# A change to a kernel

A Trainium2 kernel in Tile for eight cores. Each change is traced through the code before it is run; then its result is given, and at the end why.

## The inputs

From the reference program:

~~~python
kernel_name = 'mk_sandwich_d1_jaxref_r4_856e08'
~~~

The reference program's inputs, by name, type and shape, before any split over the cores:

~~~text
L0_attn_hidden_states: bfloat16 [4, 1024, 512]
L0_attn_W_in: bfloat16 [512, 2048]
L0_attn_b_in: bfloat16 [2048]
L0_attn_conv_w: bfloat16 [4, 1024]
L0_attn_conv_b: bfloat16 [1024]
L0_attn_W_x: bfloat16 [1024, 160]
L0_attn_W_dt: bfloat16 [128, 1024]
L0_attn_b_dt: bfloat16 [1024]
L0_attn_W_out: bfloat16 [1024, 512]
L0_attn_b_out: bfloat16 [512]
L0_attn_a_log: bfloat16 [1024, 16]
L0_attn_d_param: bfloat16 [1024]
L0_ffn_SU_ug: bfloat16 [512]
L0_ffn_SU_dp: bfloat16 [2048]
L0_ffn_Wscale_ug: bfloat16 [4096]
L0_ffn_Wscale_dp: bfloat16 [512]
L0_ffn_W_up: bfloat16 [2048, 512]
L0_ffn_W_gate: bfloat16 [2048, 512]
L0_ffn_W_down: bfloat16 [512, 2048]
~~~

## The kernel

This version passes the check below.

~~~python
import numpy as np
import ml_dtypes
from concourse import mybir
import concourse.bass as bass
AF = mybir.ActivationFunctionType
ALU = mybir.AluOpType
BF = mybir.dt.bfloat16
F32 = mybir.dt.float32
G = [list(range(8))]
W8 = ("core_a", "core_b", "hbm")
EPS = 1e-5
def input_shard_spec():
    return {
        "L0_attn_conv_w": (None, W8),
        "L0_attn_conv_b": (W8,),
        "L0_attn_W_x": (W8, None),
        "L0_attn_W_dt": (None, W8),
        "L0_attn_b_dt": (W8,),
        "L0_attn_a_log": (W8, None),
        "L0_attn_d_param": (W8,),
        "L0_ffn_W_up": (W8, None),
        "L0_ffn_W_gate": (W8, None),
        "L0_ffn_W_down": (W8, None),
        "L0_ffn_Wscale_dp": (W8,),
    }
def _had(n):
    h = np.array([[1.0]], dtype=np.float32)
    while h.shape[0] < n:
        h = np.block([[h, h], [h, -h]])
    return h
def kernel(tc, ins, outs):
    nc = tc.nc
    out = outs[0]
    I = {k.split("_", 2)[2]: v for k, v in ins.items()}
    x = I["hidden_states"]
    consts = np.zeros((128, 384), dtype=np.float32)
    consts[:, 0:128] = np.eye(128)
    consts[:, 128:256] = _had(128)
    consts[np.arange(128), 256 + np.arange(128) % 64] = 1.0
    consts[:, 320:384] = -consts[:, 256:320]
    table = nc.inline_tensor(consts.astype(ml_dtypes.bfloat16), name="consts")
    H4 = _had(4)
    H16 = _had(16)
    pid = nc.sync.partition_id()
    from contextlib import ExitStack
    with ExitStack() as es:
        cp = es.enter_context(tc.sbuf_pool(name="cp", bufs=1))
        wp = es.enter_context(tc.sbuf_pool(name="wp", bufs=2))
        psm = es.enter_context(tc.psum_pool(name="psm", bufs=2))
        psd = es.enter_context(tc.psum_pool(name="psd", bufs=2))
        psy = es.enter_context(tc.psum_pool(name="psy", bufs=1))
        dp = es.enter_context(tc.tile_pool(name="dp", bufs=2, space=bass.MemoryType.DRAM))
        def misc(name, dt=F32, n=512):
            return psm.tile([128, n], dt, name=name, tag="misc")
        cst = cp.tile([128, 384], BF, name="cst")
        nc.scalar.dma_start(out=cst[:], in_=table[:])
        ident, had, mask = cst[:, 0:128], cst[:, 128:256], cst[:, 256:320]
        xo = cp.tile([128, 4, 512], BF, name="xo")
        for b0, b1 in ((0, 1), (1, 4)):
            for h in range(2):
                nc.sync.dma_start(
                    out=xo[64 * h:64 * h + 64, b0:b1, :],
                    in_=x[b0:b1, bass.ds(pid * 64 + 512 * h, 64), :].rearrange("b q f -> q b f"),
                )
            if b0 == 0:
                wi = cp.tile([128, 4, 256], BF, name="wi")
                bi = cp.tile([128, 2], BF, name="bi")
                for g in range(2):
                    nc.sync.dma_start(
                        out=wi[:, :, 128 * g:128 * g + 128],
                        in_=I["W_in"][:, bass.ds(pid * 128 + 1024 * g, 128)].rearrange("(c p) d -> p c d", p=128),
                    )
                for g in range(2):
                    nc.sync.dma_start(out=bi[:, g:g + 1], in_=I["b_in"][bass.ds(pid * 128 + 1024 * g, 128)].rearrange("(p o) -> p o", o=1))
        wuwd = wp.tile([128, 4096], BF, name="wuwd", tag="og", bufs=1)
        wu = wuwd[:, 0:2048].rearrange("p (i f) -> p i f", i=4)
        wdn = wuwd[0:64, 2048:4096]
        wsd = cp.tile([64, 1], BF, name="wsd")
        nc.scalar.dma_start(out=wdn, in_=I["W_down"][:, :])
        nc.scalar.dma_start(out=wsd[:], in_=I["Wscale_dp"][:].rearrange("(p o) -> p o", o=1))
        vec = cp.tile([128, 7], BF, name="vec")
        nc.scalar.dma_start(out=vec[:, 0:4], in_=I["conv_w"][:, :].rearrange("k d -> d k"))
        for j, k in enumerate(("conv_b", "b_dt", "d_param")):
            nc.scalar.dma_start(out=vec[:, 4 + j:5 + j], in_=I[k][:].rearrange("(p o) -> p o", o=1))
        wx = cp.tile([128, 160], BF, name="wx")
        nc.scalar.dma_start(out=wx[:], in_=I["W_x"][:, :])
        wdt = cp.tile([128, 128], BF, name="wdt")
        nc.sync.dma_start(out=wdt[:], in_=I["W_dt"][:, :])
        alog = cp.tile([128, 16], BF, name="alog")
        nc.sync.dma_start(out=alog[:], in_=I["a_log"][:, :])
        wo = cp.tile([128, 8, 512], BF, name="wo")
        bo = cp.tile([1, 512], BF, name="bo")
        fv = cp.tile([128, 38], BF, name="fv")
        wug = [cp.tile([128, 8, 2, 256], BF, name=f"wug{c}") for c in range(4)]
        def late_loads_1():
            nc.sync.dma_start(out=fv[:, 36:38], in_=I["Wscale_ug"][bass.ds(pid * 256 + 2048, 256)].rearrange("(c p) -> p c", p=128))
            nc.sync.dma_start(out=fv[:, 0:4], in_=I["SU_ug"][:].rearrange("(c p) -> p c", p=128))
            nc.sync.dma_start(out=bo[:], in_=I["b_out"][:].rearrange("(o f) -> o f", o=1))
            for j in range(4):
                nc.sync.dma_start(out=wo[:, 2 * j:2 * j + 2, :], in_=I["W_out"][256 * j:256 * j + 256, :].rearrange("(c p) f -> p c f", p=128))
        def late_loads_2():
            for g, k in enumerate(("W_up", "W_gate")):
                nc.sync.dma_start(out=wu[:, 2 * g:2 * g + 2, :], in_=I[k][:, :].rearrange("(i p) f -> p i f", p=128))
            nc.sync.dma_start(out=fv[:, 4:20], in_=I["SU_dp"][:].rearrange("(c p) -> p c", p=128))
            nc.sync.dma_start(out=fv[:, 20:36], in_=I["Wscale_ug"][0:2048].rearrange("(c p) -> p c", p=128))
        nhalf = cp.tile([128, 4], F32, name="nhalf")
        nc.vector.memset(nhalf[:], -0.5)
        ones = cp.tile([1, 128], BF, name="ones")
        nc.vector.memset(ones[:], 1.0)
        hid = [cp.tile([128, 1027], BF, name=f"hid{i}") for i in range(2)]
        for hh in hid:
            nc.vector.memset(hh[:, 0:3], 0.0)
        pay = cp.tile([128, 256], BF, name="pay")
        nc.vector.memset(pay[:, 128:256], 0.0)
        vecf = cp.tile([128, 7], F32, name="vecf")
        diag = cp.tile([128, 5, 128], BF, name="diag")
        A = cp.tile([128, 16], F32, name="A")
        mean1 = cp.tile([128, 4], F32, name="mean1")
        nmean1 = cp.tile([128, 4], F32, name="nmean1")
        rstd1 = cp.tile([128, 4], F32, name="rstd1")
        S = {}
        W = {}
        def small(name, n=1):
            return wp.tile([128, n], F32, name=name, tag=name)
        def ln1_stats(b0, b1):
            v1 = small("v1", 4)
            for b in range(b0, b1):
                st = small("st", 6)
                mv = small("mv", 2)
                nc.vector.bn_stats(st[:], xo[:, b, :])
                nc.vector.bn_aggr(mv[:], st[:])
                nc.vector.tensor_copy(mean1[:, b:b + 1], mv[:, 0:1])
                nc.vector.tensor_scalar(v1[:, b:b + 1], mv[:, 1:2], EPS, None, ALU.add)
            nc.gpsimd.tensor_tensor(rstd1[:, b0:b1], v1[:, b0:b1], nhalf[:, b0:b1], ALU.pow)
            nc.vector.tensor_scalar(nmean1[:, b0:b1], mean1[:, b0:b1], -1.0, None, ALU.mult)
        def collective(key, outs_, sems=1):
            c = tc.collective(replica_groups=G, shared_outs=[t if isinstance(t, bass.AP) else t[:] for t in outs_], sems=sems, stream=key)
            S[key] = (c, c.__enter__())
            return S[key][1]
        def close(key):
            S.pop(key)[0].__exit__(None, None, None)
        def warm(k):
            pw = misc("pwarm")
            for _ in range(k):
                nc.tensor.matmul(pw[:, 0:384], ident, cst[:], start=True, stop=True)
        def a_norm(b):
            xn = wp.tile([128, 512], BF, name="xn", tag="xn", bufs=1)
            nc.vector.tensor_scalar(xn[:], xo[:, b, :], mean1[:, b:b + 1], rstd1[:, b:b + 1], ALU.subtract, ALU.mult)
            pt = psm.tile([128, 4, 128], BF, name="pt", tag="misc")
            for c in range(4):
                nc.tensor.transpose(pt[:, c, :], xn[:, 128 * c:128 * c + 128], ident)
            xt = wp.tile([128, 4, 128], BF, name="xt", tag="xt", bufs=1)
            nc.scalar.copy(xt[:], pt[:])
            S["xt", b] = xt
        def c1_ready(b):
            if b == 1:
                xg = wug[3][:].rearrange("p r g i -> p (r g i)").rearrange("p (r c q) -> p r c q", r=8, c=4)
            else:
                xg = wp.tile([128, 8, 4, 128], BF, name="xg", tag="xg", bufs=1)[:]
            S["xg", b] = xg
            collective("c1", [xg])
        def c1_go(b):
            cc, xg = S["c1"][1], S["xg", b]
            inc = cc.remote_dma_broadcast_einops(
                xg.rearrange("p r c q -> p r (c q)"), S.pop(("xt", b))[:].rearrange("p c q -> p (c q)"),
                remote_sem=cc.sems[0], repeat="R p f -> S p R f")
            cc.wait_inc(cc.sems[0], inc, acquire=[xg])
            close("c1")
        def a_hid(b):
            hd, xg = hid[b % 2], S["xg", b]
            for h in range(2):
                if h:
                    yield 1
                ph = misc("ph")
                for c in range(4):
                    nc.tensor.matmul(ph[:].rearrange("p (r q) -> p r q", r=8), wi[:, c, 0:128],
                                     xg[:, :, c, 64 * h:64 * h + 64], start=c == 0, stop=c == 3)
                nc.scalar.activation(hd[:, 3 + 512 * h:515 + 512 * h], ph[:], AF.Identity, bias=bi[:, 0:1])
        def a_conv(b):
            hd = hid[b % 2]
            cv = S["cv", b] = wp.tile([128, 8, 2, 64], BF, name="cv", tag="cv")
            pcs = []
            for h in range(2):
                pc = misc("pc")
                for k in range(4):
                    nc.tensor.matmul(pc[:], diag[:, k, :], hd[:, k + 512 * h:k + 512 * h + 512], start=k == 0, stop=k == 3)
                pcs.append(pc)
            yield 1
            for h, pc in enumerate(pcs):
                nc.scalar.activation(cv[:, :, h, :], pc[:].rearrange("p (s q) -> p s q", s=8), AF.Silu, bias=vec[:, 4:5])
        def a_gate(b):
            xg = S.pop(("xg", b))
            sg = S["sg", b] = wp.tile([128, 1024], BF, name="sg", tag="sg")
            for h in range(2):
                pg = misc("pg")
                for c in range(4):
                    nc.tensor.matmul(pg[:].rearrange("p (r q) -> p r q", r=8), wi[:, c, 128:256],
                                     xg[:, :, c, 64 * h:64 * h + 64], start=c == 0, stop=c == 3)
                nc.scalar.activation(sg[:, 512 * h:512 * h + 512], pg[:], AF.Silu, bias=bi[:, 1:2])
        def a_xp(b):
            xp = S["xp", b] = wp.tile([128, 8, 160], BF, name="xp", tag="xp", bufs=1)
            cvr = S["cv", b][:].rearrange("p s h q -> p s (h q)")
            for s0, s1 in ((0, 3), (3, 6), (6, 8)):
                pp = misc("pp")
                for s in range(s0, s1):
                    nc.tensor.matmul(pp[:, 160 * (s - s0):160 * (s - s0) + 160], cvr[:, s, :], wx[:], start=True, stop=True)
                nc.scalar.copy(xp[:, s0:s1, :].rearrange("p s f -> p (s f)"), pp[:, 0:160 * (s1 - s0)])
        def c2_ready(b):
            S["xr", b] = wp.tile([128, 8, 160], BF, name="xr", tag="xr", bufs=1)
            collective("c2", [S["xr", b]])
        def c2_go(b):
            cc, xr = S["c2"][1], S["xr", b]
            inc = cc.remote_dma_broadcast_einops(xr[:], S.pop(("xp", b))[:], remote_sem=cc.sems[0], rearrange="R p S f -> S p R f")
            cc.wait_inc(cc.sems[0], inc, acquire=[xr[:]])
            close("c2")
        def a_red(b):
            xr = S.pop(("xr", b))
            pr = misc("pr")
            for r in range(8):
                nc.tensor.matmul(pr[:, 0:128], xr[:, r, 0:128], ident, start=r == 0, stop=r == 7)
            for r in range(8):
                nc.tensor.matmul(pr[0:16, 128:256], xr[:, r, 144:160], ident, start=r == 0, stop=r == 7)
            for r in range(8):
                nc.tensor.matmul(pr[:, 256:272], ident, xr[:, r, 128:144], start=r == 0, stop=r == 7)
            yield 1
            nc.scalar.copy(pay[:, 0:128], pr[:, 0:128])
            nc.scalar.copy(pay[0:16, 128:256], pr[0:16, 128:256])
            bd = S["bd", b] = wp.tile([128, 16, 64], BF, name="bd", tag="xp", bufs=1)
            nc.vector.tensor_tensor(bd[:], pr[:, 256:272, None].to_broadcast([128, 16, 64]),
                                    mask[:, None, :].to_broadcast([128, 16, 64]), ALU.mult)
        def c3a_ready(b):
            S["pyg", b] = wp.tile([128, 8, 256], BF, name="pyg", tag="pyg", bufs=1)
            collective("c3a", [S["pyg", b]])
        def c3a_go(b):
            cc, pyg = S["c3a"][1], S["pyg", b]
            inc = cc.remote_dma_broadcast_einops(pyg[:], pay[:], remote_sem=cc.sems[0], repeat="R p f -> S p R f")
            cc.wait_inc(cc.sems[0], inc, acquire=[pyg[:]])
            close("c3a")
        def c3b_ready(b, j0=0, j1=4):
            S["bdg", b] = S.get(("bdg", b), []) + [wp.tile([128, 8, 4, 64], BF, name="bdg", tag="bdg", bufs=6) for _ in range(j0, j1)]
            collective("c3b", S["bdg", b][j0:j1])
        def c3b_go(b, j0=0, j1=4):
            cc, bdg, bd = S["c3b"][1], S["bdg", b], S["bd", b]
            inc = 0
            for j in range(j0, j1):
                inc += cc.remote_dma_broadcast_einops(
                    bdg[j][:].rearrange("p r n t -> p r (n t)"), bd[:, 4 * j:4 * j + 4, :].rearrange("p n t -> p (n t)"),
                    remote_sem=cc.sems[0], repeat="R p f -> S p R f")
            cc.wait_inc(cc.sems[0], inc, acquire=[t[:] for t in bdg[j0:j1]])
            close("c3b")
        def a_cd(b):
            pyg = S["pyg", b]
            cd = S["cd", b] = dp.tile([16, 1024], BF, name="cd", tag="cd")
            for h in range(2):
                nc.sync.dma_start(
                    out=cd[:, 512 * h:512 * h + 512].rearrange("n (r q) -> n r q", r=8),
                    in_=pyg[0:16, :, 128 + 64 * h:192 + 64 * h])
        def a_cb(b, j):
            t = S["cb", b, j] = wp.tile([128, 2, 1024], BF, name="cb", tag="cb", bufs=4)
            nc.sync.dma_start(
                out=t[:].rearrange("p n t -> p (n t)"),
                in_=S["cd", b][2 * j:2 * j + 2, :].rearrange("n t -> (n t)").rearrange("(o f) -> o f", o=1).to_broadcast([128, 2048]))
        def a_delta(b):
            pyg = S["pyg", b]
            dl = S["dl", b] = wp.tile([128, 1024], F32, name="dl", tag="dl")
            for h in range(2):
                pd = misc("pd")
                nc.tensor.matmul(pd[:].rearrange("p (r q) -> p r q", r=8), wdt[:], pyg[:, :, 64 * h:64 * h + 64], start=True, stop=True)
                nc.scalar.activation(dl[:, 512 * h:512 * h + 512], pd[:], AF.Softplus, bias=vec[:, 5:6])
        def a_dx(b):
            dx = S["dx", b] = wp.tile([128, 8, 2, 64], BF, name="dx", tag="dx", bufs=1)
            nc.vector.tensor_tensor(dx[:].rearrange("p r h q -> p h r q"), S["dl", b][:].rearrange("p (h r q) -> p h r q", h=2, r=8),
                                    S["cv", b][:].rearrange("p r h q -> p h r q"), ALU.mult)
        def a_dxt(b):
            px = psm.tile([128, 8, 128], BF, name="px", tag="misc")
            dxr = S.pop(("dx", b))[:].rearrange("p r h q -> p r (h q)")
            for r in range(8):
                nc.tensor.transpose(px[:, r, :], dxr[:, r, :], ident)
            dxt = S["dxt", b] = wp.tile([128, 8, 128], BF, name="dxt", tag="dxt")
            if b == 0:
                nc.vector.tensor_copy(dxt[:], px[:])
            else:
                nc.scalar.copy(dxt[:], px[:])
        def p_up_scale():
            wsg = cp.tile([128, 2], F32, name="wsg")
            nc.vector.tensor_scalar(wsg[:], fv[:, 36:38], float(512 ** -0.5), None, ALU.mult)
            for i in range(2):
                nc.vector.tensor_scalar(wu[:, 2 + i, :], wu[:, 2 + i, :], wsg[:, i:i + 1], None, ALU.mult)
        def p_up_t():
            wos = S["wos"] = wp.tile([128, 4, 2, 256], BF, name="wos", tag="act", bufs=1)
            for c in range(4):
                pw = psm.tile([128, 4, 128], BF, name="pw", tag="misc")
                for i in range(4):
                    nc.tensor.transpose(pw[:, i, :], wu[:, i, 128 * c:128 * c + 128], ident)
                nc.scalar.copy(wos[:, c].rearrange("p g i -> p (g i)"), pw[:].rearrange("p i f -> p (i f)"))
                if c == 1:
                    yield 1
        def c6_ready(j):
            collective(f"c6{j % 2}", [wug[j]])
        def c6_go(j):
            cc = S[f"c6{j % 2}"][1]
            inc = cc.remote_dma_broadcast_einops(
                wug[j][:].rearrange("p r g i -> p r (g i)"), S["wos"][:, j].rearrange("p g i -> p (g i)"),
                remote_sem=cc.sems[0], repeat="R p f -> S p R f")
            cc.wait_inc(cc.sems[0], inc, acquire=[wug[j][:]])
            close(f"c6{j % 2}")
            if j == 3:
                S.pop("wos")
        def p_dn_scale():
            wsf = cp.tile([64, 1], F32, name="wsf")
            nc.vector.tensor_copy(wsf[:], wsd[:])
            nc.vector.tensor_scalar(wdn, wdn, wsf[:, 0:1], None, ALU.mult)
        def p_dn_had(j):
            if j == 0:
                S["bb"] = wp.tile([128, 4, 4, 64], BF, name="bb", tag="fo", bufs=1)
            pw = psm.tile([128, 2, 4, 64], F32, name="pw2", tag="misc")
            for k1 in range(2):
                for c2 in range(4):
                    for c1 in range(4):
                        nc.tensor.matmul(pw[:, k1, c2, :], wdn[:, 128 * (4 * c1 + c2):128 * (4 * c1 + c2) + 128],
                                         cst[0:64, 256:320] if H4[2 * j + k1, c1] > 0 else cst[0:64, 320:384], start=c1 == 0, stop=c1 == 3)
            nc.scalar.copy(S["bb"][:, 2 * j:2 * j + 2].rearrange("p k c o -> p (k c o)"), pw[:].rearrange("p k c o -> p (k c o)"))
        def p_dn_h():
            rsc = cp.tile([128, 16], F32, name="rsc")
            nc.vector.tensor_tensor(rsc[:], fv[:, 4:20], fv[:, 20:36], ALU.mult)
            nc.vector.tensor_scalar(rsc[:], rsc[:], float(2.0 ** -10), None, ALU.mult)
            nhad = wp.tile([128, 512], BF, name="nhad", tag="jk", bufs=1)[:, 0:128]
            nc.vector.tensor_scalar(nhad, had, -1.0, None, ALU.mult)
            yield 1
            wdo = S["wdo"] = wp.tile([128, 16, 64], BF, name="wdo", tag="x1", bufs=2)
            bb = S.pop("bb")
            for h in range(2):
                ph = psm.tile([128, 2, 4, 64], F32, name="phd", tag="misc")
                for k2 in range(2):
                    for c2 in range(4):
                        nc.tensor.matmul(ph[:, k2], had if H4[2 * h + k2, c2] > 0 else nhad, bb[:, :, c2, :], start=c2 == 0, stop=c2 == 3)
                nc.vector.tensor_tensor(wdo[:].rearrange("p (a b) o -> p b a o", a=4)[:, 2 * h:2 * h + 2], ph[:],
                                        rsc[:].rearrange("p (a b) -> p b a", a=4)[:, 2 * h:2 * h + 2, :, None].to_broadcast([128, 2, 4, 64]), ALU.mult)
        def c7_ready():
            W["wdg"] = cp.tile([128, 8, 16, 64], BF, name="wdg")
            collective("c7", [W["wdg"]])
        def c7_go():
            cc, wdg = S["c7"][1], W["wdg"]
            inc = cc.remote_dma_broadcast_einops(
                wdg[:].rearrange("p r c o -> p r (c o)"), S.pop("wdo")[:].rearrange("p c o -> p (c o)"),
                remote_sem=cc.sems[0], repeat="R p f -> S p R f")
            cc.wait_inc(cc.sems[0], inc, acquire=[wdg[:]])
            close("c7")
        def p_hsu():
            suf = cp.tile([128, 8], F32, name="suf")
            nc.vector.tensor_copy(suf[:, 0:4], fv[:, 0:4])
            nc.vector.tensor_scalar(suf[:, 4:8], fv[:, 0:4], -1.0, None, ALU.mult)
            hsu = W["hsu"] = cp.tile([128, 8, 128], BF, name="hsu")
            for j in range(8):
                nc.vector.tensor_scalar(hsu[:, j, :], had, suf[:, j:j + 1], None, ALU.mult)
        ws = cp.tile([128, 8], F32, name="ws")
        def p_wo_sum():
            for j in range(4):
                nc.vector.tensor_reduce(ws[:, 2 * j:2 * j + 2], wo[:, 2 * j:2 * j + 2, :], mybir.AxisListType.X, ALU.add)
        def p_wo():
            nc.vector.tensor_scalar(ws[:], ws[:], 1.0 / 512, None, ALU.mult)
            bs = cp.tile([1, 1], F32, name="bs")
            nc.vector.tensor_reduce(bs[:], bo[:], mybir.AxisListType.X, ALU.add)
            nc.vector.tensor_scalar(bs[:], bs[:], 1.0 / 512, None, ALU.mult)
            nc.vector.tensor_scalar(bo[:], bo[:], bs[:, 0:1], None, ALU.subtract)
            for r in range(8):
                nc.vector.tensor_scalar(wo[:, r, :], wo[:, r, :], ws[:, r:r + 1], None, ALU.subtract)
                if r % 3 == 2:
                    yield 1
        def rstd_of(ss, tag):
            ve = small(tag + "e")
            rs = small(tag + "r")
            nc.vector.tensor_scalar(ve[:], ss[:], 1.0 / 512, EPS, ALU.mult, ALU.add)
            yield 1
            nc.gpsimd.tensor_tensor(rs[:], ve[:], nhalf[:, 0:1], ALU.pow)
            return rs
        def c4_ready(b):
            S["yr", b] = wp.tile([128, 8, 128], BF, name="yr", tag="yr", bufs=1)
            collective("c4", [S["yr", b]])
        def c4_go(b):
            cc, yr = S["c4"][1], S["yr", b]
            inc = cc.remote_dma_broadcast_einops(yr[:], S.pop(("yg", b))[:], remote_sem=cc.sems[0], rearrange="R p S f -> S p R f")
            cc.wait_inc(cc.sems[0], inc, acquire=[yr[:]])
            close("c4")
        def f_mid(b):
            yr = S.pop(("yr", b))
            po = misc("po")
            nc.tensor.matmul(po[:], ones[:], bo[:], start=True, stop=False)
            for r in range(8):
                nc.tensor.matmul(po[:], yr[:, r, :], wo[:, r, :], start=False, stop=r == 7)
                if r == 3:
                    yield 1
            yield 1
            jk = wp.tile([128, 512], BF, name="jk", tag="jk", bufs=1)
            ss = small("ss2")
            nc.scalar.activation(jk[:], po[:], AF.Square, accum_out=ss[:])
            x1 = S["x1", b] = wp.tile([128, 512], F32, name="x1", tag="x1", bufs=2)
            nc.scalar.copy(x1[:], po[:])
            rs2 = yield from rstd_of(ss, "l2")
            nc.vector.scalar_tensor_tensor(x1[:], x1[:], rs2[:, 0:1], xo[:, b, :], ALU.mult, ALU.add)
            yield 1
            jk = wp.tile([128, 512], BF, name="jk", tag="jk", bufs=1)
            ss = small("ss3")
            nc.scalar.activation(jk[:], x1[:], AF.Square, bias=nmean1[:, b:b + 1], accum_out=ss[:])
            rs3 = yield from rstd_of(ss, "l3")
            xm = wp.tile([128, 512], BF, name="xm", tag="xn", bufs=1)
            nc.vector.tensor_scalar(xm[:], x1[:], mean1[:, b:b + 1], rs3[:, 0:1], ALU.subtract, ALU.mult)
            yield 1
            pt = psm.tile([128, 4, 128], BF, name="pt2", tag="misc")
            for c in range(4):
                nc.tensor.transpose(pt[:, c, :], xm[:, 128 * c:128 * c + 128], ident)
            xt = wp.tile([128, 4, 128], BF, name="xt2", tag="xt", bufs=1)
            nc.scalar.copy(xt[:], pt[:])
            yield 1
            ph = misc("phx")
            for k in range(4):
                for c in range(4):
                    nc.tensor.matmul(ph[:, 128 * k:128 * k + 128], W["hsu"][:, c + (0 if H4[k, c] > 0 else 4), :],
                                     xt[:, c, :], start=c == 0, stop=c == 3)
            hx = S["hx", b] = wp.tile([128, 4, 128], BF, name="hx", tag="hx", bufs=1)
            nc.scalar.copy(hx[:], ph[:].rearrange("p (k q) -> p k q", k=4))
            S["act", b] = wp.tile([128, 16, 128], BF, name="act", tag="act", bufs=1)
        def proj(b, g, grp):
            pq = misc("pq")
            for j in range(4):
                ch = 4 * grp + j
                for c in range(4):
                    nc.tensor.matmul(pq[:, 128 * j:128 * j + 128],
                                     wug[c][:, ch // 2, g, 128 * (ch % 2):128 * (ch % 2) + 128],
                                     S["hx", b][:, c, :], start=c == 0, stop=c == 3)
            return pq
        def f_gate(b, grp):
            pq = proj(b, 1, grp)
            sf = S["sf", b, grp] = wp.tile([128, 512], BF, name="sf", tag="sf")
            nc.scalar.activation(sf[:], pq[:], AF.Silu)
        def f_up(b, grp):
            pq = proj(b, 0, grp)
            yield 1
            nc.vector.tensor_tensor(S["act", b][:, 4 * grp:4 * grp + 4, :].rearrange("p c q -> p (c q)"), pq[:],
                                    S.pop(("sf", b, grp))[:], ALU.mult)
        def f_down(b):
            act = S.pop(("act", b))
            pf = misc("pf")
            for c in range(16):
                nc.tensor.matmul(pf[:].rearrange("p (r o) -> p r o", r=8), act[:, c, :], W["wdg"][:, :, c, :], start=c == 0, stop=c == 15)
                if c % 4 == 3:
                    yield 1
            fo = wp.tile([128, 512], F32, name="fo", tag="fo", bufs=1)
            src = pf
            if b < 3:
                nc.scalar.copy(fo[:], pf[:])
                src = fo
            yield 1
            st = small("st", 6)
            mv = small("mv", 2)
            nc.vector.bn_stats(st[:], src[:])
            nc.vector.bn_aggr(mv[:], st[:])
            ve = small("l4e")
            rs = small("l4r")
            nc.vector.tensor_scalar(ve[:], mv[:, 1:2], EPS, None, ALU.add)
            yield 1
            nc.gpsimd.tensor_tensor(rs[:], ve[:], nhalf[:, 0:1], ALU.pow)
            nc.vector.tensor_scalar(fo[:], src[:], mv[:, 0:1], rs[:, 0:1], ALU.subtract, ALU.mult)
            ob = S["ob", b] = wp.tile([128, 512], BF, name="ob", tag="ob", bufs=1)
            nc.vector.tensor_tensor(ob[:], fo[:], S.pop(("x1", b))[:], ALU.add)
        def c5_ready(b):
            S["og", b] = wp.tile([128, 8, 512], BF, name="og", tag="og", bufs=1)
            collective("c5", [S["og", b]])
        def c5_go(b):
            cc, og = S["c5"][1], S["og", b]
            inc = cc.remote_dma_broadcast_einops(og[:], S.pop(("ob", b))[:], remote_sem=cc.sems[0], repeat="R p f -> S p R f")
            cc.wait_inc(cc.sems[0], inc, acquire=[og[:]])
            close("c5")
        def f_store(b):
            og = S.pop(("og", b))
            for h in range(2):
                nc.sync.dma_start(
                    out=out[b, 512 * h:512 * h + 512, :].rearrange("(r q) f -> q r f", r=8),
                    in_=og[64 * h:64 * h + 64, :, :])
        def s_exp(g):
            b, n = divmod(g, 16)
            da = S["da", g] = wp.tile([128, 1024], F32, name="da", tag="da", bufs=4)
            nc.scalar.activation(da[:], S["dl", b][:], AF.Exp, scale=A[:, n:n + 1])
        def s_dbx(g):
            b, n = divmod(g, 16)
            pb = S["pb", g] = psd.tile([128, 1024], F32, name="pb", tag="pb")
            dxt, bdg = S["dxt", b], S["bdg", b]
            for r in range(8):
                for h in range(2):
                    nc.tensor.matmul(pb[:, 512 * h + 64 * r:512 * h + 64 * r + 64],
                                     dxt[64 * h:64 * h + 64, r, :], bdg[n // 4][64 * h:64 * h + 64, r, n % 4, :], start=True, stop=True)
        def s_scan(g):
            hs = S["hs", g] = wp.tile([128, 1024], BF, name="hs", tag="hs", bufs=3)
            nc.vector.tensor_tensor_scan(hs[:], S.pop(("da", g))[:], S.pop(("pb", g))[:], 0.0, ALU.mult, ALU.add)
        def s_hc(g, eng):
            b, n = divmod(g, 16)
            hc = S["hc", g] = wp.tile([128, 1024], BF, name="hc", tag="hc", bufs=2)
            eng.tensor_tensor(hc[:], S.pop(("hs", g))[:], S["cb", b, n // 2][:, n % 2, :], ALU.mult)
        def s_sum(g):
            b, n = divmod(g, 16)
            if n == 0:
                ya = S["ya"] = psy.tile([128, 1024], F32, name="ya", tag="ya")
                for h in range(2):
                    nc.tensor.matmul(ya[:, 512 * h:512 * h + 512].rearrange("p (s q) -> p s q", s=8), diag[:, 4, :],
                                     S["cv", b][:, :, h, :], start=True, stop=False)
            hc = S.pop(("hc", g))
            for h in range(2):
                nc.tensor.matmul(S["ya"][:, 512 * h:512 * h + 512], ident, hc[:, 512 * h:512 * h + 512], start=False, stop=n == 15)
        def s_yg(b):
            yg = S["yg", b] = wp.tile([128, 8, 128], BF, name="yg", tag="yg", bufs=1)
            nc.vector.tensor_tensor(yg[:].rearrange("p s (h q) -> p h s q", h=2),
                                    S.pop("ya")[:].rearrange("p (h s q) -> p h s q", h=2, s=8),
                                    S["sg", b][:].rearrange("p (h s q) -> p h s q", h=2, s=8), ALU.mult)
        ET = mybir.EngineType
        with tc.manual_schedule(engines={ET.PE, ET.Activation, ET.DVE, ET.Pool, ET.SP}):
            late_loads_1()
            ln1_stats(0, 1)
            a_norm(0)
            c1_ready(0)
            nc.scalar.activation(A[:], alog[:], AF.Exp)
            tiny = cp.tile([128, 1], F32, name="tiny")
            nc.scalar.activation(tiny[:], A[:, 0:1], AF.Silu)
            c1_go(0)
            p_dn_scale()
            p_dn_had(0)
            nc.vector.tensor_copy(vecf[:], vec[:])
            for j in range(5):
                nc.vector.tensor_scalar(diag[:, j, :], ident, vecf[:, (0, 1, 2, 3, 6)[j]:(1, 2, 3, 4, 7)[j]], None, ALU.mult)
            nc.vector.tensor_scalar(A[:], A[:], -1.0, None, ALU.mult)
            ln1_stats(1, 4)
            warm(10)
            list(a_hid(0))
            a_norm(1)
            c1_ready(1)
            c1_go(1)
            late_loads_2()
            c2_ready(0)
            list(a_conv(0))
            a_xp(0)
            c2_go(0)
            a_gate(0)
            p_wo_sum()
            hid1 = a_hid(1)
            next(hid1)
            c3a_ready(0)
            red = a_red(0)
            next(red)
            list(red)
            c3a_go(0)
            c3b_ready(0, 0, 1)
            c3b_go(0, 0, 1)
            c3b_ready(0, 1, 2)
            nc.gpsimd.tensor_copy(tiny[:], S["pyg", 0][:, 0, 0:1])
            c3b_go(0, 1, 2)
            a_cd(0)
            p_hsu()
            a_delta(0)
            s_exp(0)
            a_dx(0)
            a_dxt(0)
            s_exp(1)
            s_exp(2)
            for j in range(4):
                a_cb(0, j)
            s_dbx(0)
            list(hid1)
            c3b_ready(0, 2, 4)
            nc.gpsimd.tensor_copy(tiny[:], S["dxt", 0][:, 0, 0:1])
            c3b_go(0, 2, 4)
            p_up_scale()
            side = {}
            def at(g, f, *a):
                side.setdefault(g, []).append((f, a))
            def run(g):
                todo = sorted(side.pop(g, []), key=lambda e: 0 if e[1] is None else 1 if e[0].__name__.endswith("_go") else 2)
                while todo:
                    f, a = todo.pop(0)
                    it = f if a is None else f(*a)
                    if it is not None:
                        k = next(it, 0)
                        if k:
                            side.setdefault(g + k, []).append((it, None))
            def now(f, *a):
                it = f(*a)
                if it is not None:
                    for _ in it:
                        pass
            at(0, p_up_t)
            for j in range(4):
                at((0, 1, 2, 12)[j], c6_ready, j)
                at((1, 2, 3, 13)[j], c6_go, j)
            at(2, p_wo)
            at(2, a_conv, 1)
            at(3, a_gate, 1)
            at(4, a_xp, 1)
            at(4, c2_ready, 1)
            at(5, c2_go, 1)
            at(6, p_dn_had, 1)
            at(7, a_red, 1)
            at(7, c3a_ready, 1)
            at(8, c3a_go, 1)
            at(8, c3b_ready, 1)
            at(9, c3b_go, 1)
            at(10, a_cd, 1)
            at(10, a_delta, 1)
            at(12, a_dx, 1)
            at(13, a_dxt, 1)
            at(8, p_dn_h)
            at(10, c7_ready)
            at(11, c7_go)
            at(5, a_norm, 2)
            at(5, c1_ready, 2)
            at(6, c1_go, 2)
            at(9, a_hid, 2)
            at(12, a_conv, 2)
            at(14, a_xp, 2)
            at(14, c2_ready, 2)
            at(15, c2_go, 2)
            for b in (2, 3):
                o = 16 * (b - 1)
                at(o + 1, a_red, b)
                at(o + 2, a_gate, b)
                at(o + 2, c3a_ready, b)
                at(o + 3, c3a_go, b)
                at(o + 5, a_cd, b)
                at(o + 6, a_delta, b)
                at(o + 7, c3b_ready, b)
                at(o + 8, c3b_go, b)
                at(o + 8, a_dx, b)
                at(o + 9, a_dxt, b)
                if b == 2:
                    at(o + 3, a_norm, 3)
                    at(o + 3, c1_ready, 3)
                    at(o + 4, c1_go, 3)
                    at(o + 7, a_hid, 3)
                    at(o + 12, a_conv, 3)
                    at(o + 14, a_xp, 3)
                    at(o + 14, c2_ready, 3)
                    at(o + 15, c2_go, 3)
            for b in range(4):
                for j in range(4, 8):
                    at(16 * b + 2 * j - 7, a_cb, b, j)
                if b < 3:
                    for j in range(4):
                        at(16 * b + 12 + j, a_cb, b + 1, j)
            for b in range(3):
                f = 16 * b + 16
                at(f + 0, c4_ready, b)
                at(f + 1, s_yg, b)
                at(f + 2, c4_go, b)
                at(f + 4, f_mid, b)
                gates, ups, down = {
                    0: ((13, 13, 19, 19), (14, 15, 22, 23), 24),
                    1: ((13, 13, 16, 16), (14, 15, 17, 18), 19),
                    2: ((12, 12, 13, 14), (13, 14, None, None), None),
                }[b]
                for grp in range(4):
                    at(f + gates[grp], f_gate, b, grp)
                    if ups[grp]:
                        at(f + ups[grp], f_up, b, grp)
                if down:
                    at(f + down, f_down, b)
                if b == 0:
                    at(f + 31, c5_ready, b)
                    at(f + 32, c5_go, b)
                    at(f + 35, f_store, b)
                elif b == 1:
                    at(f + 25, c5_ready, b)
                    at(f + 26, c5_go, b)
                    at(f + 29, f_store, b)
            for g in range(64):
                if g + 3 < 64:
                    s_exp(g + 3)
                if g + 1 < 64:
                    s_dbx(g + 1)
                s_scan(g)
                if g > 1:
                    s_sum(g - 2)
                if g == 63:
                    s_hc(g, nc.vector)
                run(g)
                if g < 63:
                    s_hc(g, nc.gpsimd)
            s_sum(62)
            s_sum(63)
            c4_ready(3)
            s_yg(3)
            c4_go(3)
            for grp in (2, 3):
                now(f_up, 2, grp)
            mid = f_mid(3)
            next(mid)
            next(mid)
            dn = f_down(2)
            for _ in range(4):
                next(dn)
            next(mid)
            next(dn)
            next(mid)
            next(mid)
            c5_ready(2)
            for _ in mid:
                pass
            for grp in range(4):
                f_gate(3, grp)
                now(f_up, 3, grp)
                if grp == 0:
                    for _ in dn:
                        pass
                    c5_go(2)
                    f_store(2)
            og = wp.tile([128, 8, 512], BF, name="og", tag="og", bufs=1)
            last = tc.collective(replica_groups=G, shared_outs=[og[:]], sems=2, stream="c5")
            cc = last.__enter__()
            now(f_down, 3)
            ob = S.pop(("ob", 3))
            incs = [cc.remote_dma_broadcast_einops(og[:, :, 256 * h:256 * h + 256], ob[:, 256 * h:256 * h + 256],
                                                   remote_sem=cc.sems[h], repeat="R p f -> S p R f") for h in range(2)]
            for h in range(2):
                cc.wait_inc(cc.sems[h], incs[h], acquire=[og[:, :, 256 * h:256 * h + 256]])
            last.__exit__(None, None, None)
            for f in range(2):
                for h in range(2):
                    nc.sync.dma_start(
                        out=out[3, 512 * h:512 * h + 512, 256 * f:256 * f + 256].rearrange("(r q) f -> q r f", r=8),
                        in_=og[64 * h:64 * h + 64, :, 256 * f:256 * f + 256])
~~~

## The check

Each version is built for the chip and then run in the instruction-level simulator with its race detector on. The run must end, and the outputs must be finite and agree with the reference within bounds. A version can fail by a data race, a semaphore race, a deadlock, NaN or inf, wrong values, a read of memory that it has not written, or a refusal by the build. The simulator fills memory that was never written with NaN and refuses most reads of bytes that still belong to an earlier tile. Tile gives a tile its slot at its first write; tiles of one tag take their slots in the order in which the code first writes them, while other ready work may be reordered; a deadlock over slots is found when the kernel is built. The race detector takes semaphore waits and drains, with what follows from them, as order. Queue order serves between TensorE's matmuls and transposes, except in the row-tile case below; on another engine it does not order a compute instruction's write after an earlier compute instruction's read, whatever the distance. It also counts as data races, when nothing orders them, two engines on one PSUM bank and 32-partition quadrant, reads included; two matmuls from different row tiles of one tiling mode into one bank and quadrant; and two Pool instructions in which different Q7 cores both read or both write the same 16 partitions, the cores being counted from each operand's start partition. A wait on an engine's compute instruction covers its earlier compute instructions. Most reads of SBUF or PSUM bytes last written under another tensor's name are refused, padding included.

## Change 1, to the kernel above

~~~diff
--- before.py
+++ after.py
@@ -201,6 +201,8 @@
             xp = S["xp", b] = wp.tile([128, 8, 160], BF, name="xp", tag="xp", bufs=1)
             cvr = S["cv", b][:].rearrange("p s h q -> p s (h q)")
             for s0, s1 in ((0, 3), (3, 6), (6, 8)):
+                if s0 == 6:
+                    yield 1
                 pp = misc("pp")
                 for s in range(s0, s1):
                     nc.tensor.matmul(pp[:, 160 * (s - s0):160 * (s - s0) + 160], cvr[:, s, :], wx[:], start=True, stop=True)
@@ -225,6 +227,7 @@
             yield 1
             nc.scalar.copy(pay[:, 0:128], pr[:, 0:128])
             nc.scalar.copy(pay[0:16, 128:256], pr[0:16, 128:256])
+            yield 1
             bd = S["bd", b] = wp.tile([128, 16, 64], BF, name="bd", tag="xp", bufs=1)
             nc.vector.tensor_tensor(bd[:], pr[:, 256:272, None].to_broadcast([128, 16, 64]),
                                     mask[:, None, :].to_broadcast([128, 16, 64]), ALU.mult)
@@ -268,7 +271,7 @@
                 nc.tensor.matmul(pd[:].rearrange("p (r q) -> p r q", r=8), wdt[:], pyg[:, :, 64 * h:64 * h + 64], start=True, stop=True)
                 nc.scalar.activation(dl[:, 512 * h:512 * h + 512], pd[:], AF.Softplus, bias=vec[:, 5:6])
         def a_dx(b):
-            dx = S["dx", b] = wp.tile([128, 8, 2, 64], BF, name="dx", tag="dx", bufs=1)
+            dx = S["dx", b] = wp.tile([128, 8, 2, 64], BF, name="dx", tag="yg", bufs=1)
             nc.vector.tensor_tensor(dx[:].rearrange("p r h q -> p h r q"), S["dl", b][:].rearrange("p (h r q) -> p h r q", h=2, r=8),
                                     S["cv", b][:].rearrange("p r h q -> p h r q"), ALU.mult)
         def a_dxt(b):
@@ -367,12 +370,16 @@
                 nc.vector.tensor_scalar(wo[:, r, :], wo[:, r, :], ws[:, r:r + 1], None, ALU.subtract)
                 if r % 3 == 2:
                     yield 1
-        def rstd_of(ss, tag):
+        def rstd_of(ss, tag, lag):
             ve = small(tag + "e")
             rs = small(tag + "r")
+            if lag:
+                yield 1
             nc.vector.tensor_scalar(ve[:], ss[:], 1.0 / 512, EPS, ALU.mult, ALU.add)
             yield 1
             nc.gpsimd.tensor_tensor(rs[:], ve[:], nhalf[:, 0:1], ALU.pow)
+            if lag:
+                yield 1
             return rs
         def c4_ready(b):
             S["yr", b] = wp.tile([128, 8, 128], BF, name="yr", tag="yr", bufs=1)
@@ -396,13 +403,13 @@
             nc.scalar.activation(jk[:], po[:], AF.Square, accum_out=ss[:])
             x1 = S["x1", b] = wp.tile([128, 512], F32, name="x1", tag="x1", bufs=2)
             nc.scalar.copy(x1[:], po[:])
-            rs2 = yield from rstd_of(ss, "l2")
+            rs2 = yield from rstd_of(ss, "l2", b < 2)
             nc.vector.scalar_tensor_tensor(x1[:], x1[:], rs2[:, 0:1], xo[:, b, :], ALU.mult, ALU.add)
             yield 1
             jk = wp.tile([128, 512], BF, name="jk", tag="jk", bufs=1)
             ss = small("ss3")
             nc.scalar.activation(jk[:], x1[:], AF.Square, bias=nmean1[:, b:b + 1], accum_out=ss[:])
-            rs3 = yield from rstd_of(ss, "l3")
+            rs3 = yield from rstd_of(ss, "l3", b < 2)
             xm = wp.tile([128, 512], BF, name="xm", tag="xn", bufs=1)
             nc.vector.tensor_scalar(xm[:], x1[:], mean1[:, b:b + 1], rs3[:, 0:1], ALU.subtract, ALU.mult)
             yield 1
@@ -494,7 +501,7 @@
             nc.vector.tensor_tensor_scan(hs[:], S.pop(("da", g))[:], S.pop(("pb", g))[:], 0.0, ALU.mult, ALU.add)
         def s_hc(g, eng):
             b, n = divmod(g, 16)
-            hc = S["hc", g] = wp.tile([128, 1024], BF, name="hc", tag="hc", bufs=2)
+            hc = S["hc", g] = wp.tile([128, 1024], BF, name="hc", tag="hc", bufs=3)
             eng.tensor_tensor(hc[:], S.pop(("hs", g))[:], S["cb", b, n // 2][:, n % 2, :], ALU.mult)
         def s_sum(g):
             b, n = divmod(g, 16)
@@ -536,7 +543,7 @@
             late_loads_2()
             c2_ready(0)
             list(a_conv(0))
-            a_xp(0)
+            list(a_xp(0))
             c2_go(0)
             a_gate(0)
             p_wo_sum()
@@ -591,20 +598,20 @@
                 at((1, 2, 3, 13)[j], c6_go, j)
             at(2, p_wo)
             at(2, a_conv, 1)
-            at(3, a_gate, 1)
-            at(4, a_xp, 1)
-            at(4, c2_ready, 1)
-            at(5, c2_go, 1)
-            at(6, p_dn_had, 1)
-            at(7, a_red, 1)
-            at(7, c3a_ready, 1)
-            at(8, c3a_go, 1)
+            at(3, a_xp, 1)
+            at(3, c2_ready, 1)
+            at(4, c2_go, 1)
+            at(5, a_gate, 1)
+            at(6, a_red, 1)
+            at(6, c3a_ready, 1)
+            at(7, c3a_go, 1)
             at(8, c3b_ready, 1)
             at(9, c3b_go, 1)
-            at(10, a_cd, 1)
-            at(10, a_delta, 1)
-            at(12, a_dx, 1)
-            at(13, a_dxt, 1)
+            at(9, a_cd, 1)
+            at(9, a_delta, 1)
+            at(10, a_dx, 1)
+            at(11, a_dxt, 1)
+            at(7, p_dn_had, 1)
             at(8, p_dn_h)
             at(10, c7_ready)
             at(11, c7_go)
@@ -620,8 +627,8 @@
                 o = 16 * (b - 1)
                 at(o + 1, a_red, b)
                 at(o + 2, a_gate, b)
-                at(o + 2, c3a_ready, b)
-                at(o + 3, c3a_go, b)
+                at(o + 3, c3a_ready, b)
+                at(o + 4, c3a_go, b)
                 at(o + 5, a_cd, b)
                 at(o + 6, a_delta, b)
                 at(o + 7, c3b_ready, b)
@@ -630,9 +637,9 @@
                 at(o + 9, a_dxt, b)
                 if b == 2:
                     at(o + 3, a_norm, 3)
-                    at(o + 3, c1_ready, 3)
-                    at(o + 4, c1_go, 3)
-                    at(o + 7, a_hid, 3)
+                    at(o + 4, c1_ready, 3)
+                    at(o + 5, c1_go, 3)
+                    at(o + 8, a_hid, 3)
                     at(o + 12, a_conv, 3)
                     at(o + 14, a_xp, 3)
                     at(o + 14, c2_ready, 3)
@@ -645,14 +652,14 @@
                         at(16 * b + 12 + j, a_cb, b + 1, j)
             for b in range(3):
                 f = 16 * b + 16
-                at(f + 0, c4_ready, b)
-                at(f + 1, s_yg, b)
-                at(f + 2, c4_go, b)
-                at(f + 4, f_mid, b)
-                gates, ups, down = {
-                    0: ((13, 13, 19, 19), (14, 15, 22, 23), 24),
-                    1: ((13, 13, 16, 16), (14, 15, 17, 18), 19),
-                    2: ((12, 12, 13, 14), (13, 14, None, None), None),
+                at(f + 1, c4_ready, b)
+                at(f + 2, s_yg, b)
+                at(f + 3, c4_go, b)
+                at(f + 5, f_mid, b)
+                gates, ups, down, c5 = {
+                    0: ((20, 20, 25, 25), (21, 22, 26, 27), 28, 35),
+                    1: ((17, 17, 20, 20), (18, 19, 21, 22), 23, 29),
+                    2: ((13, 13, 14, 15), (14, 15, None, None), None, None),
                 }[b]
                 for grp in range(4):
                     at(f + gates[grp], f_gate, b, grp)
@@ -660,22 +667,21 @@
                         at(f + ups[grp], f_up, b, grp)
                 if down:
                     at(f + down, f_down, b)
-                if b == 0:
-                    at(f + 31, c5_ready, b)
-                    at(f + 32, c5_go, b)
-                    at(f + 35, f_store, b)
-                elif b == 1:
-                    at(f + 25, c5_ready, b)
-                    at(f + 26, c5_go, b)
-                    at(f + 29, f_store, b)
+                    at(f + c5, c5_ready, b)
+                    at(f + c5 + 1, c5_go, b)
+                    at(f + c5 + 4, f_store, b)
             for g in range(64):
                 if g + 3 < 64:
                     s_exp(g + 3)
                 if g + 1 < 64:
                     s_dbx(g + 1)
                 s_scan(g)
-                if g > 1:
-                    s_sum(g - 2)
+                if 2 < g < 63:
+                    s_sum(g - 3)
+                if g == 62:
+                    s_sum(60)
+                if g == 63:
+                    s_sum(61)
                 if g == 63:
                     s_hc(g, nc.vector)
                 run(g)
@@ -686,6 +692,8 @@
             c4_ready(3)
             s_yg(3)
             c4_go(3)
+            while side:
+                run(min(side))
             for grp in (2, 3):
                 now(f_up, 2, grp)
             mid = f_mid(3)
~~~

### Trace

1. Hunks in order.
- `a_xp` becomes a generator, yielding before its third `pp` (misc PSUM, tags xp and misc).
- `a_red` gains a second yield before `bd`, so `pr` is held one trip longer.
- `dx` moves to tag "yg", bufs=1.
- `rstd_of` gets `lag`, with two more yields when b < 2.
- `hc` goes to 3 slots.
- `list(a_xp(0))` drains the new generator.
- b=1 work is re-timed (xp 3, c2 3/4, gate 5, red 6, c3a 6/7, cd and delta 9, dx 10, dxt 11, `p_dn_had` 7).
- For b=2,3, c3a moves by one; c1(3) and `a_hid(3)` move by one.
- c4, `s_yg`, `f_mid`, the gates, ups, down and c5 are shifted.
- `s_sum` lags by 3.
- `while side: run(min(side))` is added after `c4_go(3)`.

2. Is any generator left undrained or called as a plain function? `a_xp` is called by `list(a_xp(0))` and through `at`; `run` advances a returned iterator and files it under `g + k`. `red` gets `next` then `list`, which passes both yields. `rstd_of` is reached only by `yield from`, with three arguments at both places. For `f_mid(3)`, `b < 2` is false, so the hand-counted `next(mid)` calls keep their meaning.

3. Does c2_go(1) send xp before its last third exists? `a_xp(1)` runs at 3 and its rest at 4, where `c2_go` also sits. The sort key gives continuations 0 and `_go` 1, so the third copy is written first. The same holds at 15 and 31. For `a_red(1)`: 6 matmuls, 7 `pay` copies ahead of `c3a_go(1)`, 8 `bd`; `c3b_go` is at 9. For b=2: 17, 18, 19; `c3a_go` at 20, `c3b_go` at 24. For b=3: 33, 34, 35; 36 and 40. Each producer is traced before its consumer.

4. Tag xp, one slot: xp(1) at 3 follows the sends of bd(0) before the loop; bd(1) at 8 follows c2_go at 4; xp(2) at 14 follows c3b_go(1) at 9; bd(2) at 19 follows 15. No inversion.

5. Tag yg: first writes in order are dx0, dx1 (10), yg0 (18), dx2 (24), yg1 (34), dx3 (40), yg2 (50), yg3. Releases are `a_dxt` 11, c4_go 19, dxt 25, c4_go 35, dxt 41, c4_go 51. Each falls before the next write. Both shapes are 2048 bytes per partition; the dropped dx tag pays for the third hc slot, so space is level.

6. Are all 64 `s_sum` issued once? g=3..62 gives 0..59; g=62 adds 60, g=63 gives 61, then 62 and 63 follow. `hc(g)` needs `hc(g-3)` freed by `s_sum(g-3)`, issued in trip g before `s_hc(g)`. hc(63) on VectorE needs hc(60), read in trip 62.
The single `ya`: `s_sum(15)` comes at 18 before `run(18)`, which holds `s_yg(0)`; `s_sum(16)` reopens it at 19. Trips 34/35 and 50/51 repeat this. cv(2), activated at 13, needs cv(0), last read by `s_sum(0)` at 3 and `a_dx(0)`.

7. Tag sg, two slots: `at(18, a_gate, 2)` is inserted before `at(18, s_yg, 0)`, so sg(2) is written in code ahead of the last read of sg(0). Is that a cycle? ScalarE stops at the first Silu until `s_yg(0)` runs. VectorE reaches it after `s_scan(18)`, whose da(18) was issued at 15 and pb(18) at 17. `ya` needs `s_sum(15)`, ahead of `a_gate` on the TensorE queue; yg's slot was freed at 11. So `s_yg(0)` waits for nothing behind the stopped Silu. pr still holds one misc slot at 18; pg0 takes the other, then pg1 follows its evacuation. Trip 34 repeats this with sg(1), `s_sum(31)` and yg0 sent. The chain ends.

8. Two misc slots: can two suspended holders block a third tile?
- Trip 7: pr plus `pw2` of `p_dn_had(1)`, evacuated by ScalarE in the same trip. Trip 8 frees pr.
- Trips 12 and 28: `a_conv` holds both; no later misc tile stands in either trip, and the next trip's continuation frees them.
- Trips 21 to 23: po is held; `a_delta(2)` at 22 cycles through the other slot.
- Trip 37: pq of `f_up(0,0)` and po of `f_mid(1)` fill both. At 38 the continuation's multiply frees pq before `a_delta(3)` and `f_up(0,1)` in order; at 39 ScalarE copies po.
- Trips 53 to 55 have the same form; `f_down(1)` at 55 starts after both are evacuated.
- Trips 47, 48 and 59, 60: pf is held, and pt2 or phx takes the other slot.

9. Does the longer `f_mid` finish before its gates? `f_mid(0)` starts at 21: po done at 22, x1 at 23, ve 24, pow 25, residual 26, ss3 27, ve 28, pow 29, xm 30, pt2 31, hx 32; gates start at 36. `f_mid(1)`: 37 to 48, gates at 49. `f_mid(2)` without lag: 53 to 60, gates at 61. hx(0) is last read at 43, hx(1) at 54. `f_up` grp 3 continues at 44 and 55, first in those trips, before `f_down` pops act. act(1) is first written at 51, after act(0)'s last matmul at 47.
x1(0) is released at 50 and x1(2) written at 55. ob(0) at 50, c5 at 51/52; ob(1) at 61 as a continuation, c5 at 61/62.

10. The tail: `f_up(2,1)` starts at 63 and continues at 64; `f_store(1)` is at 65. Both are taken by the new `while side`. At 63 `f_gate(2,3)` needs the sf slot of (2,1), freed at 64. Its Silu blocks ScalarE meanwhile. VectorE needs s_scan(63), its s_hc, then `s_yg(3)`; that last needs `s_sum(63)` on TensorE. The gate's matmuls lie ahead and use the slot freed once Silu (2,2) ends, which waits only for the VectorE multiply at the head of `run(63)`. No ScalarE work is needed between, so `run(64)` is reached. `f_store(1)` precedes `c5_ready(2)`, freeing og.

11. Other moved reads: `a_gate(1)` at 5 reads wug[3], which c6_ready(3) takes at 12. c1_ready(3) at 20 follows `a_gate(2)` at 18, freeing xg. `p_dn_had(1)` at 7 fills bb before `p_dn_h`'s matmuls at 9. `pay` is rewritten at 18, after c3a_go(1) at 7. Each stream is closed before it is reopened. The printed lines do not show which engines serve the collectives.

12. No fault was found. The riskiest new access is sg(2) written before `s_yg(0)` in trip 18; it closes because `s_sum(g - 3)` and `s_scan(g)` stand ahead of `run(g)`, so the release cannot depend on the blocked Silu. The forecast is a pass, with a slot deadlock as the remaining risk.

Verdict before the run: it passes the check (chance of passing: 85 in 100).

### Result

The version passed the check.

## Why change 1 passed

A near version read memory that it had not written, or went out of bounds:

~~~text
concourse.bass_interp.WorkerFailure: Worker process crashed during simulation: 1 (exit code 1), 2 (exit code 1), 3 (exit code 1), 4 (exit code 1), 5 (exit code 1), 6 (exit code 1), 7 (exit code 1), 8 (exit code 1)
Worker 1 raised RuntimeError: Attempt to read data for sbuf tensor act_3138 (id: 397) accessed memory that's potentially conflicting with
- act_2576 (line 429, id: 330)
(The other workers' errors are in this exception's `raised`, and on stderr.)
~~~

From that version to this one:

~~~diff
--- before.py
+++ after.py
@@ -693,4 +693,6 @@
             s_yg(3)
             c4_go(3)
+            while side:
+                run(min(side))
             for grp in (2, 3):
                 now(f_up, 2, grp)
~~~

The easiest place to break was work pushed past the last trip. `run` files a generator's remainder under `g + k`, and the loop calls `run` only up to 63. The new row `2: ((13, 13, 14, 15), (14, 15, None, None), None, None)` with f = 48 puts `f_up(2, 1)` at 63. Its matmuls run there, but its `yield 1` moves the multiply into `act[:, 4:8, :]` to 64. `f_store(1)`, at 32 + 29 + 4, lands at 65. The lines `while side:` and `run(min(side))` execute both before `dn = f_down(2)` starts reading `act`.

The near version differs only by lacking those two lines. There trip 64 never runs, so the columns of chunks 4 to 7 keep what the previous `act`, of batch 1, left in the one-slot tag. `f_down(2)` multiplies all 16 chunks, so it reads them. The message fits: a read of `act_3138` met memory last held by `act_2576` (batches 2 and 1: only batch 2's `act` lacks columns, since every other `act` is written in full, and the tag has one slot). The missing `f_store(1)` would also have left `out[1]` unstored; the run stopped before showing that.

The rules come from the code (only the drain serves keys above 63) and from the check and the message (most reads of stale bytes under an earlier tile's name are refused).

On a chip. No chip run of this version is shown, and a pass in the simulator leaves that open.

The trace in hindsight. The forecast was right. Step 10 decided it: it placed the multiply at 64 and `f_store(1)` at 65, and closed both with `while side`. The near run confirms the first; it stopped before it could show the second.

Step 7 names the wrong release in "Trip 34 repeats this with sg(1), `s_sum(31)` and yg0 sent": the yg slot was last held by dx(2), released by `a_dxt` at 25. Step 8 is false in "59, 60: pf is held": `f_down(1)` starts at 55 and copies pf at 59, so phx at 60 meets no pf. Step 9's "first in those trips" is not exact: at 44 and 55 the continuation of `f_mid(1)` or `f_mid(2)` stands ahead of that of `f_up`, though both precede `f_down`. None of these changes the outcome.

The pass settles the sg, misc and sf slot doubts of steps 7, 8 and 10. Step 11 left the collectives' engines open for lack of printed lines.

To carry over. When work in a trip-keyed schedule is moved later, add each generator's yields to its start trip, and check that every key past the last trip is drained before the first reader of its result.
